# A change to a kernel

A Trainium2 kernel in raw Bass. Each change is traced through the code before it is run; then its result is given, and at the end why.

## The inputs

The reference program's inputs, by name, type and shape:

~~~text
x: float32 [8, 256, 256]
ctx_1024: float32 [8, 77, 256]
L0_xattn_Wq: float32 [256, 256]
L0_xattn_Wk: float32 [256, 256]
L0_xattn_Wv: float32 [256, 256]
L0_xattn_gate: float32 [1, 16, 1, 1]
L0_xattn_ln_g: float32 [256]
L0_xattn_ln_b: float32 [256]
L0_xattn_Wp: float32 [256, 256]
L0_xattn_bp: float32 [256]
L0_ffn_ln1_weight: float32 [256]
L0_ffn_ln1_bias: float32 [256]
L0_ffn_ln2_weight: float32 [256]
L0_ffn_ln2_bias: float32 [256]
L0_ffn_qkv_weight: float32 [384, 256]
L0_ffn_proj_weight: float32 [256, 256]
L0_ffn_router_weight: float32 [16, 256]
L0_ffn_moe_w1: float32 [16, 512, 256]
L0_ffn_moe_w2: float32 [16, 256, 512]
~~~

## The kernel

This version passes the check below. Parts that the changes do not touch are left out, as marked.

~~~python
from contextlib import ExitStack
import numpy as np
import concourse.bass as bass
import concourse.mybir as mybir
F32 = mybir.dt.float32
F16 = mybir.dt.float16
BF16 = mybir.dt.bfloat16
U32 = mybir.dt.uint32
ALU = mybir.AluOpType
ACT = mybir.ActivationFunctionType
AX = mybir.AxisListType
P = 128
B, N, DIM = 8, 256, 256
HALVES = N // P
CTX = 77
H, HD = 16, 16
KV_H = 4
REP = H // KV_H
SOFT = N + CTX - 1
CTX_SOFT = CTX - 1
KEYS = N + CTX
NT = B * N // P
E, TOP, FFN = 16, 2, 512
CAP = -(-B * N * TOP * 5 // (E * 4))
TRASH = E * CAP
EPS = 1e-5
SCALE = HD ** -0.5
QKV = (H + 2 * KV_H) * HD
PAIRS = H // 2
GROUP = 8
PARTS = 4
STACK = PARTS * HD
# ... lines 33 to 38 stand in the diff
    pass
def wait(eng, semaphore, value):
    if not isinstance(value, int) or value > 0:
        eng.wait_ge(semaphore, value)
def hold(eng, held, semaphore, value):
# ... lines 44 to 53 left out
def heads(ap):
    return ap.rearrange("p (h d) -> p h d", d=HD)
def cross_attention(nc, sb, sem, s):
    ps = s.ps
    xn = sb("xn", [P, HALVES, DIM])
    xct = sb("xct", [P, 2, KEYS])
    qh, ql = (sb(n, [P, 2, N], F16) for n in ("qh", "ql"))
    kh, kl = (sb(n, [P, 2, KEYS], F16) for n in ("kh", "kl"))
    qs = [sb(f"qs{i}", [ROWS, H, N], F16) for i in range(2)]
    ks = [sb(f"ks{i}", [ROWS, H, KEYS], F16) for i in range(2)]
    vh = [sb(f"vh{i}", [P, 3, H, VW], F16) for i in range(2)]
    vl = [sb(f"vl{i}", [P, 3, H, VW], F16) for i in range(2)]
    v0f = sb("v0f", [CTX, DIM])
    tv0 = [sb(f"tv0{i}", [P, DIM]) for i in range(2)]
    nmx = sb("nmx", [P, HALVES, H], F16)
    mrow = [sb(f"mrow{i}", [GROUP, N], F16) for i in range(2)]
    pf = [sb(f"pf{i}", [P, 3, 512]) for i in range(2)]
    ph = [sb(f"ph{i}", [P, 3, 512], F16) for i in range(2)]
    pl = [sb(f"pl{i}", [P, 3, 512], F16) for i in range(2)]
    rs = sb("rs", [P, HALVES, H])
    o32 = sb("o32", [P, HALVES, DIM])
    ob = sb("ob", [P, HALVES, DIM], BF16)
    z = sb("z", [P, HALVES, DIM])
    zt = sb("zt", [P, 2, N])
    bn_a, bn_c = (sb(n, [P, HALVES, 6]) for n in ("bn_a", "bn_c"))
    mv_a, mv_c = (sb(n, [P, HALVES, 2]) for n in ("mv_a", "mv_c"))
    ve_a, ve_c = (sb(n, [P, HALVES]) for n in ("ve_a", "ve_c"))
    rstd_a, rstd_c = (sb(n, [P, HALVES]) for n in ("rstd_a", "rstd_c"))
    init_done = sem("init_done")
    var_a, rstd_a_done, xn_done, bias_added = sem("var_a"), sem("rstd_a_done"), sem("xn_done"), sem("bias_added")
    xt_ps, xct_done = sem("xt_ps"), sem("xct_done")
    q_ps, k_ps, v_ps, v0_ps = sem("q_ps"), sem("k_ps"), sem("v_ps"), sem("v0_ps")
    q_hi, k_hi, v_hi, v0_done = sem("q_hi"), sem("k_hi"), sem("v_hi"), sem("v0_done")
    q_lo, k_lo, v_lo, tv0_done = sem("q_lo"), sem("k_lo"), sem("v_lo"), sem("tv0_done")
    stacked = sem("stacked")
# ... lines 89 to 95 stand in the diff
    qkv_ps, qkv_done = sem("qkv_ps"), sem("qkv_done")
    own_a, own_c, held_dve, held_pool = sem("own_a"), sem("own_c"), sem("held_dve"), sem("held_pool")
    STACK_DMAS = 2 * PARTS * 2
    with nc.Block() as block:
        @block.sync
        def _(sp):
            s.load_constants(sp)
            def stack_parts(b, par):
                def put(dst, src, rows):
                    for g in range(2):
                        for r in rows:
                            sp.dma_start(dst[r * HD:(r + 1) * HD, g * GROUP:(g + 1) * GROUP, :],
                                         src[:, g, :]).then_inc(stacked, 16)
                sp.wait_ge(q_hi, b + 1)
                put(qs[par], qh, (0, 1))
                sp.wait_ge(q_lo, b + 1)
                put(qs[par], ql, (2, 3))
                sp.wait_ge(k_hi, 2 * b + 2)
                put(ks[par], kh, (0, 2))
                sp.wait_ge(k_lo, 2 * b + 2)
                put(ks[par], kl, (1, 3))
            def put_maxima(b, par, g):
                sp.wait_ge(mrow_done, 2 * b + g + 1)
# ... lines 119 to 132 left out
        def _(pool):
            def init():
                for t in (0, 1):
                    pool.memset(vh[t][:], 1.0)
                    pool.memset(vl[t][:], 0.0)
# ... lines 138 to 140 left out
            def power(b, per, k, ready, ve, rstd, done):
                pool.wait_ge(ready, b * per + k + 1)
                pool.tensor_tensor(rstd[:], ve[:], s.minus_half[:, 0:HALVES], ALU.pow).then_inc(done, 1)
# ... lines 144 to 149 left out
            def hi(b, p):
                t = PAIRS * b + p
                if not (isinstance(b, int) and t < 2):
                    pool.wait_ge(pv, t - 1)
                hold(pool, held_pool, exped, 3 * t + 2)
                pool.tensor_scalar(ph[p % 2][:, 0:2, :], pf[p % 2][:, 0:2, :], 1.0, 0.0, ALU.mult,
                                   ALU.add).then_inc(p_hi, 1)
# ... lines 157 to 170 stand in the diff
            pool.wait_ge(s.const_in, s.N_CONST)
            iteration(None, 0, None)
            iteration(0, 1, None)
            with pool.Fori(0, (B - 2) // 2) as i:
                for odd in (0, 1):
                    n = 2 * i + 1 + odd
# ... lines 177 to 179 left out
        @block.tensor
        def _(pe):
            def transposes(src, bank):
                for f in range(2):
                    for t in range(HALVES):
# ... lines 185 to 233 stand in the diff
                    pe.wait_ge(mrow_done, 2 * a + 1)
                for e in range(2):
                    i = pe.matmul(ps[:, 3 + e, 0:SOFT], qs[par][0:STACK + 1, 2 * p + e, t * P:(t + 1) * P],
                                  ks[par][0:STACK + 1, 2 * p + e, 0:SOFT], start=True, stop=True)
                i.then_inc(max_ps, 1)
            def max_rows(a, g):
                pe.wait_ge(max_done, UNITS * a + (g + 1) * UNITS // 2)
                rows = ps[0:GROUP, 3, 0:P].bitcast(F16)
                for t in range(HALVES):
                    i = pe.transpose(rows[:, t * P:(t + 1) * P], nmx[:, t, g * GROUP:(g + 1) * GROUP],
                                     s.id16[:])
                i.then_inc(mrow_ps, 1)
            def score(b, par, p, e):
                t = PAIRS * b + p
                if e == 0 and p % 4 == 0:
                    pe.wait_ge(mrow_in[p // 4], 16 * (b + 1))
                h = 2 * p + e
                if not (isinstance(b, int) and t == 0):
                    pe.wait_ge(exped, 3 * t - 2 + e)
                for c in range(2):
                    i = pe.matmul(ps[:, e, c * N:(c + 1) * N], ks[par][:, h, c * P:(c + 1) * P],
                                  qs[par][:, h, :], start=True, stop=True)
                i.then_inc(scores, 1)
            def score_ctx(b, par, p):
                t = PAIRS * b + p
                if not (isinstance(b, int) and t == 0):
                    pe.wait_ge(exped, 3 * t)
                for e in range(2):
                    i = pe.matmul(ps[0:CTX_SOFT, 2, e * N:(e + 1) * N], ks[par][:, 2 * p + e, 2 * P:SOFT],
                                  qs[par][:, 2 * p + e, :], start=True, stop=True)
                i.then_inc(scores, 1)
# ... lines 265 to 271 stand in the diff
                for q in range(HALVES):
                    n = 0
                    for left, right in ((ph, vh), (ph, vl), (pl, vh)):
                        for c in range(3):
                            k = P if c < 2 else CTX_SOFT
                            slab, at = (e, c * N) if c < 2 else (2, e * N)
                            i = pe.matmul(ps[:, 5 + q, h * VW:(h + 1) * VW],
                                          left[p % 2][0:k, slab, at + q * P:at + (q + 1) * P],
                                          right[par][0:k, c, h, :], start=n == 0, stop=n == 8)
# ... lines 281 to 291 stand in the diff
                for t in range(HALVES):
                    for f in range(2):
                        i = pe.matmul(ps[:, 7, t * DIM:(t + 1) * DIM], zt[:, f, t * P:(t + 1) * P],
                                      s.wp_sb[:, f, :], start=f == 0, stop=f == 1)
                i.then_inc(wp_ps, 1)
            def y_t(c, a):
                pe.wait_ge(y_done, c + 1)
                if a is not None:
                    pe.wait_ge(tv0_done, a + 1)
                transposes(z, 7).then_inc(yt_ps, 1)
            def project_qkv(c, t):
                if t == 0:
                    pe.wait_ge(yt_done, 2 * c + 2)
                else:
                    pe.wait_ge(qkv_done, 2 * c + 2)
                for f in range(2):
                    i = pe.matmul(ps[:, 7, 0:QKV], zt[:, f, t * P:(t + 1) * P], s.wqkv_sb[:, f, :],
                                  start=f == 0, stop=f == 1)
                i.then_inc(qkv_ps, 1)
# ... lines 311 to 355 stand in the diff
            iteration(None, 0, None, 1)
            iteration(0, 1, None, 0)
            with pe.Fori(0, (B - 2) // 2) as i:
                for odd in (0, 1):
                    n = 2 * i + 1 + odd
                    iteration(n, n + 1, n - 1, 1 - odd)
            iteration(B - 1, None, B - 2, 1)
            iteration(None, None, B - 1, 0)
        @block.scalar
        def _(act):
            def copy(dst, src):
                return act.activation(dst, src, ACT.Copy)
# ... lines 368 to 388 stand in the diff
                copy(mrow[g][:], ps[0:GROUP, 3, 0:P].bitcast(F16)).then_inc(mrow_done, 1)
# ... lines 390 to 396 stand in the diff
                act.wait_ge(scores, 3 * t + 3)
                act.activation(pf[p % 2][0:CTX_SOFT, 2, :], ps[0:CTX_SOFT, 2, :], ACT.Exp,
                               scale=SCALE).then_inc(exped, 1)
            def affine(dst, gain, bias, done):
                for f in range(2):
                    act.activation(dst[:, f, :], ps[:, 7, f * N:(f + 1) * N], ACT.Identity,
                                   bias=bias[:, f:f + 1], scale=gain[:, f:f + 1]).then_inc(done, 1)
            def z_t(c):
                act.wait_ge(zt_ps, c + 1)
                affine(zt, s.g_sb, s.b_sb, zt_done)
            def y_t(c):
                act.wait_ge(yt_ps, c + 1)
                affine(zt, s.g1_sb, s.b1_sb, yt_done)
            def store_qkv(c, t):
                act.wait_ge(qkv_ps, 2 * c + t + 1)
                copy(s.qkv[:, HALVES * c + t, :], ps[:, 7, 0:QKV]).then_inc(qkv_done, 1)
# ... lines 413 to 439 stand in the diff
            act.wait_ge(s.tgate_done, 1)
            copy(s.gate_sb[:], s.tgate[:]).then_inc(qkv_done, 1)
            act.wait_ge(init_done, 2)
            iteration(None, 0, None, 1)
            iteration(0, 1, None, 0)
            with act.Fori(0, (B - 2) // 2) as i:
                for odd in (0, 1):
                    n = 2 * i + 1 + odd
                    iteration(n, n + 1, n - 1, 1 - odd)
# ... lines 449 to 451 left out
        def _(dve):
            A_STEPS, C_STEPS = 4, 15
            def moments(own, src, bn, mv, ve, ready):
                for t in range(HALVES):
                    own.step(dve.bn_stats(bn[:, t, :], src(t)))
                hold(dve, held_dve, own.semaphore, own.base + own.n)
                for t in range(HALVES):
                    own.step(dve.bn_aggr(mv[:, t, :], bn[:, t, :]))
                own.settle()
                dve.tensor_scalar(ve[:], mv[:, :, 1], EPS, None, ALU.add).then_inc(ready, 1)
            def center(dst, src, mv, rstd):
                for t in range(HALVES):
                    i = dve.tensor_scalar(dst(t), src(t), mv[:, t, 0:1], rstd[:, t:t + 1], ALU.subtract,
# ... lines 465 to 470 left out
            def norm_x(a):
                moments(Own(dve, own_a, A_STEPS * a), rows(s.x1, a), bn_a, mv_a, ve_a, var_a)
            def center_x(a):
                dve.wait_ge(rstd_a_done, a + 1)
# ... lines 475 to 493 stand in the diff
                dve.tensor_tensor(heads(tv0[par][:]), heads(ps[:, 7, 0:DIM]),
                                  s.tgate[:].unsqueeze(2).to_broadcast([P, H, HD]),
                                  ALU.mult).then_inc(tv0_done, 1)
            def max_unit(a, u):
                p, t = u // HALVES, u % HALVES
                dve.wait_ge(max_ps, UNITS * a + u + 1)
                dve.tensor_reduce(nmx[:, t, 2 * p:2 * p + 2], ps[:, 3:5, 0:SOFT], AX.X, ALU.max,
                                  negate=True).then_inc(max_done, 1)
            def lo(b, p):
                t = PAIRS * b + p
# ... lines 504 to 512 stand in the diff
                own.step(dve.reciprocal(rs[:], out[:, :, :, HD]))
                own.settle()
                for t in range(HALVES):
                    i = dve.tensor_tensor(heads(o32[:, t, :]), out[:, t, :, 0:HD],
                                          rs[:, t, :].unsqueeze(2).to_broadcast([P, H, HD]), ALU.mult)
                i.then_inc(pv_read, 1)
                dve.wait_ge(pv_read, c + 1)
                own.step(dve.tensor_tensor(ob[:], o32[:], tv0[par][:].unsqueeze(1).to_broadcast(
                    [P, HALVES, DIM]), ALU.add))
                own.settle()
                moments(own, part(ob), bn_c, mv_c, ve_c, var_c)
            def center_attended(c):
                dve.wait_ge(rstd_c_done, 3 * c + 1)
                center(part(z), part(ob), mv_c, rstd_c).then_inc(z_done, 1)
            def residual(own, c):
                dve.wait_ge(wp_ps, c + 1)
                dve.wait_ge(bias_added, c + 1)
                for t in range(HALVES):
                    i = dve.tensor_tensor(s.x1[:, HALVES * c + t, :], ps[:, 7, t * DIM:(t + 1) * DIM],
                                          s.x1[:, HALVES * c + t, :], ALU.add)
                i.then_inc(wp_read, 1)
                hold(dve, held_dve, wp_read, c + 1)
                moments(own, rows(s.x1, c), bn_c, mv_c, ve_c, var_c)
            def second_norm(own, c):
                dve.wait_ge(rstd_c_done, 3 * c + 2)
                own.step(center(rows(s.hid, c), rows(s.x1, c), mv_c, rstd_c))
                hold(dve, held_dve, own_c, own.base + own.n)
                moments(own, rows(s.hid, c), bn_c, mv_c, ve_c, var_c)
            def center_second(c):
                dve.wait_ge(rstd_c_done, 3 * c + 3)
                center(part(z), rows(s.hid, c), mv_c, rstd_c).then_inc(y_done, 1)
            def iteration(b, a, c, par):
# ... lines 545 to 581 stand in the diff
                dve.memset(qs[t][STACK:ROWS, :, :], 0.0)
                i = dve.memset(ks[t][STACK:ROWS, :, :], 1.0)
            i.then_inc(init_done, 1)
            dve.wait_ge(s.x_in[0], 16)
# ... lines 586 to 592 left out
            with dve.Fori(0, (B - 2) // 2) as i:
                for odd in (0, 1):
                    n = 2 * i + 1 + odd
                    iteration(n, n + 1, n - 1, 1 - odd)
            iteration(B - 1, None, B - 2, 1)
            iteration(None, None, B - 1, 0)
def second_attention(nc, sb, sem, s):
    ps = s.ps
    prod = [sb(f"prod{i}", [P, B, DIM]) for i in range(2)]
    sc = [sb(f"sc{i}", [P, B, B, H]) for i in range(HALVES)]
    red = [sb(f"red{i}", [P, B, H]) for i in range(HALVES)]
    inv = [sb(f"inv{i}", [P, B, H]) for i in range(HALVES)]
    ao = [sb(f"ao{i}", [P, B, DIM]) for i in range(HALVES)]
# ... lines 606 to 610 left out
    centered = [sb(f"centered{i}", [P, DIM]) for i in range(2)]
# ... lines 612 to 621 left out
    def score_product(eng, half, k, g, dst):
        n = B - k
        q = s.qkv[:, half::HALVES, g * REP * HD:(g + 1) * REP * HD][:, k:B, :]
        key = s.qkv[:, HALVES * k + half, H * HD + g * HD:H * HD + (g + 1) * HD]
        return eng.tensor_tensor(
            dst[:, 0:n, g * REP * HD:(g + 1) * REP * HD].rearrange("p q (r d) -> p q r d", d=HD),
            q.rearrange("p q (r d) -> p q r d", d=HD),
            key.unsqueeze(1).unsqueeze(1).to_broadcast([P, n, REP, HD]), ALU.mult)
    def value_product(eng, half, q, g, dst):
        n = q + 1
        at = (H + KV_H) * HD + g * HD
        v = s.qkv[:, half::HALVES, at:at + HD][:, 0:n, :]
        w = sc[half][:, q, 0:n, g * REP:(g + 1) * REP]
        return eng.tensor_tensor(
            dst[:, 0:n, g * REP * HD:(g + 1) * REP * HD].rearrange("p k (r d) -> p k r d", d=HD),
            w.unsqueeze(3).to_broadcast([P, n, REP, HD]),
            v.unsqueeze(2).to_broadcast([P, n, REP, HD]), ALU.mult)
    with nc.Block() as block:
# ... lines 640 to 669 left out
        def _(dve):
            own = Own(dve, own_d, 0)
            def round_(half, r):
# ... lines 673 to 678 left out
                if r < B:
                    q = B - r
                    dve.tensor_reduce(sc[half][:, r:B, r, :],
                                      prod[n % 2][:, 0:q, :].rearrange("p q (h d) -> p q h d", d=HD),
# ... lines 683 to 688 left out
            def softmax(half):
                by_key = sc[half][:].rearrange("p q k h -> p q h k")
                dve.wait_ge(prod_read, ROUNDS * half + B)
                own.step(dve.tensor_reduce(red[half][:], by_key, AX.X, ALU.max))
                own.settle()
                dve.tensor_tensor(sc[half][:], sc[half][:], red[half][:].unsqueeze(2).to_broadcast(
                    [P, B, B, H]), ALU.subtract).then_inc(shifted, 1)
                dve.wait_ge(exp_done, half + 1)
                own.step(dve.tensor_reduce(red[half][:], by_key, AX.X, ALU.add))
                own.settle()
                own.step(dve.reciprocal(inv[half][:], red[half][:]))
                own.settle()
                dve.tensor_tensor(sc[half][:], sc[half][:], inv[half][:].unsqueeze(2).to_broadcast(
                    [P, B, B, H]), ALU.mult).then_inc(weighted, 1)
                dve.wait_ge(weighted, half + 1)
            def hidden(half):
                for k in range(B):
                    t, n = HALVES * k + half, B * half + k
                    dve.wait_ge(proj_ps, n + 1)
                    dve.tensor_tensor(s.hid[:, t, :], ps[:, 2 + n % 2, 0:DIM], s.hid[:, t, :],
                                      ALU.add).then_inc(hid_done, 1)
                    dve.wait_ge(hid_done, n + 1)
                    own.step(dve.bn_stats(bn[:, k, :], s.hid[:, t, :]))
                own.settle()
                for k in range(B):
                    own.step(dve.bn_aggr(mv[half][:, k, :], bn[:, k, :]))
                own.settle()
                dve.tensor_scalar(ve[half][:], mv[half][:, :, 1], EPS, None, ALU.add).then_inc(var_d, 1)
                dve.wait_ge(rstd_done, half + 1)
                for k in range(B):
# ... lines 719 to 721 left out
                    dve.tensor_scalar(centered[n % 2][:], s.hid[:, t, :], mv[half][:, k, 0:1],
                                      rstd[half][:, k:k + 1], ALU.subtract,
# ... lines 724 to 749 left out
        def _(pe):
# ... lines 751 to 754 left out
            for half in range(HALVES):
                for k in range(B):
# ... lines 757 to 764 left out
                    for f in range(2):
                        i = pe.matmul(ps[:, 2 + n % 2, 0:DIM], aot[n % 2][:, f, :], s.wproj_sb[:, f, :],
# ... lines 767 to 780 left out
def route(nc, sb, sem, s):
    ps = s.ps
# ... lines 783 to 799 left out
    with nc.Block() as block:
# ... lines 801 to 812 left out
        def _(dve):
            own = Own(dve, own_e, 0)
            def do(*instructions):
                for i in instructions:
                    own.step(i)
                own.settle()
# ... lines 819 to 821 left out
            dve.tensor_tensor(probs[:], tiles(4), over_experts(mx), ALU.subtract).then_inc(shifted, 1)
# ... lines 823 to 837 left out
            for k in range(TOP):
# ... lines 839 to 846 left out
                do(dve.tensor_tensor(row[k][:], row[k][:], s.trash_sb[:, k, :], ALU.subtract),
# ... lines 848 to 852 left out
def run_experts(nc, sb, sem, s):
    ps = s.ps
    w1r = [sb(f"w1r{i}", [P, 2, FFN]) for i in range(2)]
    w2r = [sb(f"w2r{i}", [P, FFN // P, DIM]) for i in range(2)]
    xr = [sb(f"xr{i}", [P, len(EXPERT_TILES), DIM]) for i in range(2)]
    xt = [sb(f"xt{i}", [P, 2, CAP]) for i in range(2)]
    act_t = [sb(f"act_t{i}", [P, FFN // P, CAP]) for i in range(2)]
    y = [sb(f"y{i}", [P, len(EXPERT_TILES), DIM]) for i in range(2)]
    got = [[sb(f"got{k}{i}", [P, DIM]) for i in range(2)] for k in range(TOP)]
# ... lines 862 to 868 left out
    xt_ps, xt_done, up_ps, up_done, down_ps, y_done = (
# ... lines 870 to 874 left out
    with nc.Block() as block:
        @block.sync
        def _(sp):
# ... lines 878 to 895 left out
            with sp.Fori(0, (E - 2) // 2) as i:
                for par in (0, 1):
                    e = 2 * i + par
                    sp.wait_ge(xt_ps, e + 1)
# ... lines 900 to 929 left out
        def _(pe):
            def transposes(e, par):
                pe.wait_ge(rows_in[par], 32 * (e // 2 + 1) if isinstance(e, int) else 16 * (e - par) + 32)
                wait(pe, xt_done, 2 * e)
                for f in range(2):
                    for n, (at, m) in enumerate(EXPERT_TILES):
                        i = pe.transpose(ps[:, f, at:at + m], xr[par][0:m, n, f * P:(f + 1) * P],
                                         s.id32[0:m, 0:m])
                i.then_inc(xt_ps, 1)
# ... lines 939 to 948 left out
            def down(e, par):
                pe.wait_ge(up_done, F * e + F)
                for n, (at, m) in enumerate(EXPERT_TILES):
                    wait(pe, y_done, len(EXPERT_TILES) * (e - 1) + n + 1)
                    for j in range(F):
                        i = pe.matmul(ps[0:m, 4 + n, 0:DIM], act_t[par][:, j, at:at + m], w2r[par][:, j, :],
# ... lines 955 to 957 left out
            def expert(e, par, last=False):
                up(e, par)
                if not last:
# ... lines 961 to 968 left out
            expert(E - 1, 1, last=True)
# ... lines 970 to 980 left out
        def _(dve):
            def copy_xt(e, par):
                dve.wait_ge(xt_ps, e + 1)
                for f in range(2):
                    dve.tensor_copy(xt[par][:, f, :], ps[:, f, 0:CAP]).then_inc(xt_done, 1)
            def copy_y(e, par):
                wait(dve, y_out[par], 32 * (e // 2) if isinstance(e, int) else 16 * (e - par))
                for n, (at, m) in enumerate(EXPERT_TILES):
                    dve.wait_ge(down_ps, len(EXPERT_TILES) * e + n + 1)
                    dve.tensor_copy(y[par][0:m, n, :], ps[0:m, 4 + n, 0:DIM]).then_inc(y_done, 1)
            def expert(e, par, last=False):
                if not last:
# ... lines 993 to 1001 left out
            expert(E - 1, 1, last=True)
            own = Own(dve, own_f, 0)
            for t in range(NT):
                dve.wait_ge(gathered[t % 2], 16 * TOP * (t // 2 + 1))
                own.step(dve.scalar_tensor_tensor(s.x1[:, t, :], got[0][t % 2][:], s.gates[0][:, t:t + 1],
                                                  s.x1[:, t, :], ALU.mult, ALU.add))
                own.settle()
                dve.scalar_tensor_tensor(s.x1[:, t, :], got[1][t % 2][:], s.gates[1][:, t:t + 1],
                                         s.x1[:, t, :], ALU.mult, ALU.add).then_inc(weighed, 1)
def bass_xattn_moe(nc, x, ctx_t, wq, wk, wv, gate, ln_g, ln_b, wp, bp, ln1_w, ln1_b, ln2_w, ln2_b,
                   wqkv, wproj, wrouter, w1, w2, ident, before, ctx0_row, experts, expert_base,
                   trash_rows, out):
    with ExitStack() as whole:
# ... lines 1015 to 1019 left out
        def sem(name):
            return whole.enter_context(nc.semaphore(name))
        sb = allocator(whole)
        s.ps = whole.enter_context(nc.psum_tensor("ps", [P, 8, 512], F32))
        s.slots_dram = nc.dram_tensor("expert_slots", (TRASH + TOP * NT * P, DIM), F32).ap()
        s.ffn_dram = nc.dram_tensor("expert_results", (E * CAP, DIM), F32).ap()
        s.w1, s.w2 = w1, w2
        s.out_rows = out.rearrange("b (h p) d -> (b h) p d", p=P)
        s.x1 = sb("x1", [P, NT, DIM])
        s.hid = sb("hid", [P, NT, DIM])
        s.id32 = sb("id32", [P, P])
        s.minus_half = sb("minus_half", [P, NT])
        s.wproj_sb = sb("wproj_sb", [P, 2, DIM])
        s.wr_sb = sb("wr_sb", [P, 2, E])
        s.w2n_sb, s.b2n_sb = sb("w2n_sb", [P, DIM]), sb("b2n_sb", [P, DIM])
# ... lines 1035 to 1045 left out
        with ExitStack() as first:
            sb = allocator(first)
            s.zeros = sb("zeros", [P, 4 * DIM])
            s.id16 = sb("id16", [P, P], F16)
            s.wq_sb, s.wk_sb, s.wv_sb, s.wp_sb = (
                sb(n, [P, 2, DIM]) for n in ("wq_sb", "wk_sb", "wv_sb", "wp_sb"))
            s.wqkv_sb = sb("wqkv_sb", [P, 2, QKV])
            s.g_sb, s.b_sb, s.g1_sb, s.b1_sb = (sb(n, [P, 2]) for n in ("g_sb", "b_sb", "g1_sb", "b1_sb"))
            s.bp_sb = sb("bp_sb", [P, DIM])
            s.gate_sb, s.tgate = sb("gate_sb", [P, H]), sb("tgate", [P, H])
            s.ctx0_sb = sb("ctx0_sb", [CTX, P])
            s.ctx_sb = sb("ctx_sb", [P, B, 2, CTX])
            early = [(s.id32, ident), (s.ctx_sb, ctx_t), (s.wq_sb, wq), (s.wk_sb, wk), (s.wv_sb, wv),
# ... lines 1059 to 1085 left out
        s.ln2 = whole.enter_context(nc.sbuf_tensor("ln2", [P, NT, DIM], F32))
# ... lines 1087 to 1090 left out
        with ExitStack() as last:
            run_experts(nc, allocator(last), sem, s)
# ... lines 1093 to 1095 left out
def kernel(**inputs):
# ... lines 1097 to 1101 left out
    def by_head_dim(w):
        return w.reshape(DIM, 2, GROUP, HD).transpose(0, 1, 3, 2).reshape(DIM, DIM)
# ... lines 1104 to 1106 left out
    ctx0_row = np.zeros((CTX, P), np.float32)
    ctx0_row[CTX - 1] = 1.0
    before = np.stack([np.triu(np.ones((P, P), np.float32), 1), np.ones((P, P), np.float32)], axis=1)
    trash = (TRASH + np.arange(TOP * NT * P, dtype=np.float32).reshape(TOP, NT, P)).transpose(2, 0, 1)
    arrays = {
        "x": a["x"],
        "ctx_t": ctx.reshape(B, CTX, 2, P).transpose(3, 0, 2, 1),
# ... lines 1114 to 1148 left out
~~~

## The check

Each version is built for the chip and then run in the instruction-level simulator with its race detector on. The run must end, and the outputs must be finite and agree with the reference within bounds. A version can fail by a data race, a semaphore race, a deadlock, NaN or inf, wrong values, a read of memory that it has not written, or a refusal by the build. The simulator fills memory that was never written with NaN and refuses most reads of bytes that still belong to an earlier tile. The race detector takes semaphore waits and drains, with what follows from them, as order. Queue order serves between TensorE's matmuls and transposes, except in the row-tile case below; on another engine it does not order a compute instruction's write after an earlier compute instruction's read, whatever the distance. It also counts as data races, when nothing orders them, two engines on one PSUM bank and 32-partition quadrant, reads included; two matmuls from different row tiles of one tiling mode into one bank and quadrant; and two Pool instructions in which different Q7 cores both read or both write the same 16 partitions, the cores being counted from each operand's start partition. A wait on an engine's compute instruction covers its earlier compute instructions. Most reads of SBUF or PSUM bytes last written under another tensor's name are refused, padding included.

## Change 1, to the kernel above

~~~diff
--- before.py
+++ after.py
@@ -33,6 +33,8 @@
 ROWS = STACK + 2
 VW = HD + 1
 UNITS = PAIRS * HALVES
+OWN_UNITS = {0: range(8, 11), 1: range(11, 13), 2: range(13, 16)}
+NEXT_UNITS = {4: range(0, 2), 5: range(2, 5), 6: range(5, 8)}
 MASKED = -1e30
 EXPERT_TILES = [(s, min(P, CAP - s)) for s in range(0, CAP, P)]
 class Shared:
@@ -89,7 +91,8 @@
     max_ps, max_done = sem("max_ps"), sem("max_done")
     mrow_ps, mrow_done = sem("mrow_ps"), sem("mrow_done")
     mrow_in = [sem("mrow_in0"), sem("mrow_in1")]
-    scores, exped, p_hi, p_lo, pv = sem("scores"), sem("exped"), sem("p_hi"), sem("p_lo"), sem("pv")
+    scores, exped, p_hi, p_lo, ctx_lo, pv = (
+        sem("scores"), sem("exped"), sem("p_hi"), sem("p_lo"), sem("ctx_lo"), sem("pv"))
     pv_read, var_c, rstd_c_done = sem("pv_read"), sem("var_c"), sem("rstd_c_done")
     z_done, zt_ps, zt_done = sem("z_done"), sem("zt_ps"), sem("zt_done")
     wp_ps, wp_read, y_done, yt_ps, yt_done = sem("wp_ps"), sem("wp_read"), sem("y_done"), sem("yt_ps"), sem("yt_done")
@@ -157,14 +160,17 @@
                 hold(pool, held_pool, exped, 3 * t + 3)
                 pool.tensor_scalar(ph[p % 2][0:CTX_SOFT, 2, :], pf[p % 2][0:CTX_SOFT, 2, :], 1.0, 0.0,
                                    ALU.mult, ALU.add).then_inc(p_hi, 1)
+                pool.wait_ge(p_hi, 2 * t + 2)
+                pool.tensor_tensor(pl[p % 2][0:CTX_SOFT, 2, :], pf[p % 2][0:CTX_SOFT, 2, :],
+                                   ph[p % 2][0:CTX_SOFT, 2, :], ALU.subtract).then_inc(ctx_lo, 1)
             def iteration(b, a, c):
                 for p in range(PAIRS):
+                    if p == 0 and a is not None:
+                        power(a, 1, 0, var_a, ve_a, rstd_a, rstd_a_done)
+                    if c is not None and p in (1, 3, 4):
+                        power(c, 3, {1: 0, 3: 1, 4: 2}[p], var_c, ve_c, rstd_c, rstd_c_done)
                     if b is not None:
                         hi(b, p)
-                    if p == 0 and a is not None:
-                        power(a, 1, 0, var_a, ve_a, rstd_a, rstd_a_done)
-                    if c is not None and p in (0, 2, 3):
-                        power(c, 3, {0: 0, 2: 1, 3: 2}[p], var_c, ve_c, rstd_c, rstd_c_done)
                     if p == 1 and a is not None:
                         add_bias(a)
             init()
@@ -185,49 +191,54 @@
                         i = pe.transpose(ps[:, bank, f * N + t * P:f * N + (t + 1) * P],
                                          src[:, t, f * P:(f + 1) * P], s.id32[:])
                 return i
-            def x_t(a):
+            def x_t(a, c):
                 pe.wait_ge(xn_done, a + 1)
-                wait(pe, mrow_done, 2 * a)
-                transposes(xn, 3).then_inc(xt_ps, 1)
+                if c is not None:
+                    pe.wait_ge(qkv_done, 2 * c + 1)
+                else:
+                    wait(pe, tv0_done, a)
+                transposes(xn, 7).then_inc(xt_ps, 1)
             def project_q(a):
                 pe.wait_ge(xct_done, 2 * a + 2)
-                wait(pe, max_done, UNITS * a)
                 for g in range(2):
                     for f in range(2):
-                        i = pe.matmul(ps[:, 4, g * N:(g + 1) * N], s.wq_sb[:, f, g * P:(g + 1) * P],
+                        i = pe.matmul(ps[:, 7, g * N:(g + 1) * N], s.wq_sb[:, f, g * P:(g + 1) * P],
                                       xct[:, f, 0:N], start=f == 0, stop=f == 1)
                 i.then_inc(q_ps, 1)
             def project_k(a, g):
-                if g == 1:
+                if g == 0:
                     pe.wait_ge(q_lo, a + 1)
+                else:
+                    pe.wait_ge(k_lo, 2 * a + 1)
                 for f in range(2):
-                    i = pe.matmul(ps[:, 3 + g, 0:KEYS], s.wk_sb[:, f, g * P:(g + 1) * P],
+                    i = pe.matmul(ps[:, 7, 0:KEYS], s.wk_sb[:, f, g * P:(g + 1) * P],
                                   xct[:, f, :], start=f == 0, stop=f == 1)
                 i.then_inc(k_ps, 1)
-            def project_v(a):
-                pe.wait_ge(k_lo, 2 * a + 1)
-                for c in range(2):
-                    for f in range(2):
-                        i = pe.matmul(ps[:, 3, c * DIM:(c + 1) * DIM], xct[:, f, c * P:(c + 1) * P],
-                                      s.wv_sb[:, f, :], start=f == 0, stop=f == 1)
-                i.then_inc(v_ps, 1)
-                pe.wait_ge(k_lo, 2 * a + 2)
-                for f in range(2):
-                    i = pe.matmul(ps[0:CTX, 4, 0:DIM], xct[:, f, N:KEYS], s.wv_sb[:, f, :],
-                                  start=f == 0, stop=f == 1)
-                i.then_inc(v_ps, 1)
-            def spread_v0(a, c):
-                pe.wait_ge(v0_done, a + 1)
+            def project_v(a, c):
                 if c is not None:
                     pe.wait_ge(wp_read, c + 1)
                 else:
-                    wait(pe, tv0_done, a)
+                    pe.wait_ge(k_lo, 2 * a + 2)
+                for n in range(2):
+                    for f in range(2):
+                        i = pe.matmul(ps[:, 7, n * DIM:(n + 1) * DIM], xct[:, f, n * P:(n + 1) * P],
+                                      s.wv_sb[:, f, :], start=f == 0, stop=f == 1)
+                i.then_inc(v_ps, 1)
+            def project_ctx_v(a):
+                pe.wait_ge(v_lo, 2 * a + 1)
+                for f in range(2):
+                    i = pe.matmul(ps[0:CTX, 7, 0:DIM], xct[:, f, N:KEYS], s.wv_sb[:, f, :],
+                                  start=f == 0, stop=f == 1)
+                i.then_inc(v_ps, 1)
+            def spread_v0(a):
+                pe.wait_ge(v0_done, a + 1)
+                pe.wait_ge(v_lo, 2 * a + 2)
                 pe.matmul(ps[:, 7, 0:DIM], s.ctx0_sb[:], v0f[:], start=True, stop=True).then_inc(v0_ps, 1)
             def max_unit(a, par, u):
                 p, t = u // HALVES, u % HALVES
                 if u == 0:
                     pe.wait_ge(stacked, 16 * STACK_DMAS * (a + 1))
-                    pe.wait_ge(v_lo, 2 * a + 2)
+                    wait(pe, mrow_done, 2 * a)
                 else:
                     pe.wait_ge(max_done, UNITS * a + u)
                 if u == UNITS // 2:
@@ -265,7 +276,8 @@
             def values(b, par, p, e):
                 t = PAIRS * b + p
                 if e == 0:
-                    pe.wait_ge(p_lo, 2 * t + 2)
+                    pe.wait_ge(p_lo, t + 1)
+                    pe.wait_ge(ctx_lo, t + 1)
                     if p == 0:
                         wait(pe, pv_read, b)
                 h = 2 * p + e
@@ -281,11 +293,12 @@
                             n += 1
                 if e == 1:
                     i.then_inc(pv, 1)
-            def z_t(c, last):
+            def z_t(c, a):
                 pe.wait_ge(z_done, c + 1)
-                pe.wait_ge(qkv_done, 2 * c + 1)
-                if not last:
-                    pe.wait_ge(tv0_done, c + 2)
+                if a is not None:
+                    pe.wait_ge(k_lo, 2 * a + 2)
+                else:
+                    pe.wait_ge(qkv_done, 2 * c + 1)
                 transposes(z, 7).then_inc(zt_ps, 1)
             def project_out(c):
                 pe.wait_ge(zt_done, 2 * c + 2)
@@ -311,45 +324,56 @@
             def iteration(b, a, c, par):
                 odd = 1 - par
                 for p in range(PAIRS):
-                    unit = [4 * (p - 4) + k for k in range(4)] if a is not None and p >= 4 else []
-                    if p == 6 and a is not None:
+                    units = []
+                    if b is not None and p in OWN_UNITS:
+                        units = [(b, par, u) for u in OWN_UNITS[p]]
+                    if a is not None and p in NEXT_UNITS:
+                        units = [(a, odd, u) for u in NEXT_UNITS[p]]
+                    def unit():
+                        if units:
+                            max_unit(*units.pop(0))
+                    if p == 3 and b is not None:
+                        max_rows(b, 1)
+                    if p == 7 and a is not None:
                         max_rows(a, 0)
+                    if b is not None:
+                        score(b, par, p, 0)
+                        score(b, par, p, 1)
+                        score_ctx(b, par, p)
+                    unit()
+                    if a is not None:
+                        if p == 0:
+                            x_t(a, c)
+                        if p == 1:
+                            project_q(a)
+                        if p == 2:
+                            project_k(a, 1)
+                        if p == 4:
+                            project_ctx_v(a)
+                    if c is not None:
+                        if p == 3:
+                            project_out(c)
+                        if p == 5:
+                            y_t(c, a)
+                        if p in (6, 7):
+                            project_qkv(c, p - 6)
+                    unit()
                     for e in range(2):
-                        if unit:
-                            max_unit(a, odd, unit[e])
-                        if b is not None:
-                            score(b, par, p, e)
-                    if b is not None:
-                        score_ctx(b, par, p)
-                    for e in range(2):
-                        if unit:
-                            max_unit(a, odd, unit[2 + e])
                         if p == 0 and c is not None:
                             values(c, odd, PAIRS - 1, e)
                         elif p > 0 and b is not None:
                             values(b, par, p - 1, e)
-                    if p == 1:
-                        if a is not None:
-                            x_t(a)
-                        if c is not None:
-                            z_t(c, b is None)
-                    if p == 2:
-                        if a is not None:
-                            project_q(a)
-                            project_k(a, 0)
-                        if c is not None:
-                            project_out(c)
-                        if a is not None:
-                            project_k(a, 1)
+                        if e == 0:
+                            unit()
+                    if p == 1 and a is not None:
+                        project_k(a, 0)
+                    if p == 2 and c is not None:
+                        z_t(c, a)
                     if p == 3 and a is not None:
-                        project_v(a)
-                        spread_v0(a, c)
-                    if c is not None and p == 4:
-                        y_t(c, a)
-                    if c is not None and p in (5, 6):
-                        project_qkv(c, p - 5)
-                if a is not None:
-                    max_rows(a, 1)
+                        project_v(a, c)
+                    if p == 4 and a is not None:
+                        spread_v0(a)
+                    assert not units
             pe.wait_ge(init_done, 2)
             pe.wait_ge(s.const_in, s.N_CONST)
             pe.wait_ge(s.id16_done, 1)
@@ -368,21 +392,22 @@
             def x_t(a):
                 copy(xct[:, :, N:KEYS], s.ctx_sb[:, a, :, :]).then_inc(xct_done, 1)
                 act.wait_ge(xt_ps, a + 1)
-                copy(xct[:, :, 0:N], ps[:, 3, :].rearrange("p (f n) -> p f n", f=2)).then_inc(xct_done, 1)
+                copy(xct[:, :, 0:N], ps[:, 7, :].rearrange("p (f n) -> p f n", f=2)).then_inc(xct_done, 1)
             def split_q(a):
                 wait(act, stacked, 16 * STACK_DMAS * a)
                 act.wait_ge(q_ps, a + 1)
-                copy(qh[:], ps[:, 4, :].rearrange("p (g n) -> p g n", g=2)).then_inc(q_hi, 1)
+                copy(qh[:], ps[:, 7, :].rearrange("p (g n) -> p g n", g=2)).then_inc(q_hi, 1)
             def split_k(a, g):
                 act.wait_ge(k_ps, 2 * a + g + 1)
-                copy(kh[:, g, :], ps[:, 3 + g, 0:KEYS]).then_inc(k_hi, 1)
+                copy(kh[:, g, :], ps[:, 7, 0:KEYS]).then_inc(k_hi, 1)
             def split_v(a, par):
                 act.wait_ge(v_ps, 2 * a + 1)
                 copy(vh[par][:, 0:2, :, 0:HD],
-                     ps[:, 3, :].rearrange("p (c h d) -> p c h d", c=2, h=H)).then_inc(v_hi, 1)
+                     ps[:, 7, :].rearrange("p (c h d) -> p c h d", c=2, h=H)).then_inc(v_hi, 1)
+            def split_ctx_v(a, par):
                 act.wait_ge(v_ps, 2 * a + 2)
-                copy(v0f[:], ps[0:CTX, 4, 0:DIM]).then_inc(v0_done, 1)
-                copy(vh[par][0:CTX, 2, :, 0:HD], heads(ps[0:CTX, 4, 0:DIM])).then_inc(v_hi, 1)
+                copy(v0f[:], ps[0:CTX, 7, 0:DIM]).then_inc(v0_done, 1)
+                copy(vh[par][0:CTX, 2, :, 0:HD], heads(ps[0:CTX, 7, 0:DIM])).then_inc(v_hi, 1)
             def max_rows(a, g):
                 act.wait_ge(mrow_ps, 2 * a + g + 1)
                 wait(act, mrow_in[g], 16 * a)
@@ -390,7 +415,8 @@
             def exponentials(b, p):
                 t = PAIRS * b + p
                 if not (isinstance(b, int) and t < 2):
-                    act.wait_ge(p_lo, 2 * t - 2)
+                    act.wait_ge(p_lo, t - 1)
+                    act.wait_ge(ctx_lo, t - 1)
                 for e in range(2):
                     act.wait_ge(scores, 3 * t + e + 1)
                     act.activation(pf[p % 2][:, e, :], ps[:, e, :], ACT.Exp, scale=SCALE).then_inc(exped, 1)
@@ -413,27 +439,31 @@
             def iteration(b, a, c, par):
                 odd = 1 - par
                 for p in range(PAIRS):
-                    if p == 6 and a is not None:
+                    if p == 3 and b is not None:
+                        max_rows(b, 1)
+                    if p == 7 and a is not None:
                         max_rows(a, 0)
                     if b is not None:
                         exponentials(b, p)
-                    if p == 1:
-                        if a is not None:
+                    if a is not None:
+                        if p == 0:
                             x_t(a)
-                        if c is not None:
+                        if p == 1:
+                            split_q(a)
+                            split_k(a, 0)
+                        if p == 2:
+                            split_k(a, 1)
+                        if p == 4:
+                            split_v(a, odd)
+                            split_ctx_v(a, odd)
+                    if c is not None:
+                        if p == 3:
                             z_t(c)
-                    if p == 2 and a is not None:
-                        split_q(a)
-                        split_k(a, 0)
-                        split_k(a, 1)
-                    if p == 3 and a is not None:
-                        split_v(a, odd)
-                    if c is not None and p == 4:
-                        y_t(c)
-                    if c is not None and p in (5, 6):
-                        store_qkv(c, p - 5)
-                if a is not None:
-                    max_rows(a, 1)
+                        if p == 6:
+                            y_t(c)
+                            store_qkv(c, 0)
+                        if p == 7:
+                            store_qkv(c, 1)
             act.wait_ge(s.const_in, s.N_CONST)
             copy(s.id16[:], s.id32[:]).then_inc(s.id16_done, 1)
             act.activation(s.tgate[:], s.gate_sb[:], ACT.Tanh).then_inc(s.tgate_done, 1)
@@ -475,19 +505,20 @@
                 center(part(xn), rows(s.x1, a), mv_a, rstd_a).then_inc(xn_done, 1)
             def split_q(a):
                 dve.wait_ge(q_hi, a + 1)
-                dve.tensor_tensor(ql[:], ps[:, 4, :].rearrange("p (g n) -> p g n", g=2), qh[:],
+                dve.tensor_tensor(ql[:], ps[:, 7, :].rearrange("p (g n) -> p g n", g=2), qh[:],
                                   ALU.subtract).then_inc(q_lo, 1)
             def split_k(a, g):
                 dve.wait_ge(k_hi, 2 * a + g + 1)
-                dve.tensor_tensor(kl[:, g, :], ps[:, 3 + g, 0:KEYS], kh[:, g, :],
+                dve.tensor_tensor(kl[:, g, :], ps[:, 7, 0:KEYS], kh[:, g, :],
                                   ALU.subtract).then_inc(k_lo, 1)
             def split_v(a, par):
                 dve.wait_ge(v_hi, 2 * a + 1)
                 dve.tensor_tensor(vl[par][:, 0:2, :, 0:HD],
-                                  ps[:, 3, :].rearrange("p (c h d) -> p c h d", c=2, h=H),
+                                  ps[:, 7, :].rearrange("p (c h d) -> p c h d", c=2, h=H),
                                   vh[par][:, 0:2, :, 0:HD], ALU.subtract).then_inc(v_lo, 1)
+            def split_ctx_v(a, par):
                 dve.wait_ge(v_hi, 2 * a + 2)
-                dve.tensor_tensor(vl[par][0:CTX, 2, :, 0:HD], heads(ps[0:CTX, 4, 0:DIM]),
+                dve.tensor_tensor(vl[par][0:CTX, 2, :, 0:HD], heads(ps[0:CTX, 7, 0:DIM]),
                                   vh[par][0:CTX, 2, :, 0:HD], ALU.subtract).then_inc(v_lo, 1)
             def gate_v0(a, par):
                 dve.wait_ge(v0_ps, a + 1)
@@ -504,9 +535,6 @@
                 dve.wait_ge(p_hi, 2 * t + 1)
                 dve.tensor_tensor(pl[p % 2][:, 0:2, :], pf[p % 2][:, 0:2, :], ph[p % 2][:, 0:2, :],
                                   ALU.subtract).then_inc(p_lo, 1)
-                dve.wait_ge(p_hi, 2 * t + 2)
-                dve.tensor_tensor(pl[p % 2][0:CTX_SOFT, 2, :], pf[p % 2][0:CTX_SOFT, 2, :],
-                                  ph[p % 2][0:CTX_SOFT, 2, :], ALU.subtract).then_inc(p_lo, 1)
             def attended(own, c, par):
                 dve.wait_ge(pv, PAIRS * c + PAIRS)
                 out = ps[:, 5:7, 0:H * VW].rearrange("p q (h w) -> p q h w", w=VW)
@@ -545,37 +573,51 @@
                 odd = 1 - par
                 own = Own(dve, own_c, C_STEPS * c) if c is not None else None
                 for p in range(PAIRS):
-                    if p == 0:
-                        if a is not None:
-                            norm_x(a)
+                    units = []
+                    if b is not None and p in OWN_UNITS:
+                        units = [(b, u) for u in OWN_UNITS[p]]
+                    if a is not None and p in NEXT_UNITS:
+                        units = [(a, u) for u in NEXT_UNITS[p]]
+                    def unit():
+                        if units:
+                            max_unit(*units.pop(0))
+                    if p == 0 and a is not None:
+                        norm_x(a)
+                    if p == 0 and c is not None:
+                        lo(c, PAIRS - 1)
+                    elif p > 0 and b is not None:
+                        lo(b, p - 1)
+                    unit()
+                    if p == 0 and a is not None:
+                        center_x(a)
+                    if p == 1:
                         if c is not None:
                             attended(own, c, odd)
-                    if p == 2:
                         if a is not None:
                             split_q(a)
-                            split_k(a, 0)
-                        if c is not None:
-                            residual(own, c)
-                        if a is not None:
-                            split_k(a, 1)
-                    if p == 3:
+                    if p == 2 and c is not None:
+                        center_attended(c)
+                    unit()
+                    if p == 1 and a is not None:
+                        split_k(a, 0)
+                    if p == 2 and a is not None:
+                        split_k(a, 1)
+                    if p == 3 and c is not None:
+                        residual(own, c)
+                    if p == 4:
                         if a is not None:
                             split_v(a, odd)
+                        if c is not None:
+                            second_norm(own, c)
+                        if a is not None:
+                            split_ctx_v(a, odd)
+                    if p == 5:
+                        if a is not None:
                             gate_v0(a, odd)
                         if c is not None:
-                            second_norm(own, c)
-                    if p >= 4 and a is not None:
-                        for k in range(4):
-                            max_unit(a, 4 * (p - 4) + k)
-                    if b is not None:
-                        lo(b, p)
-                    if p == 0:
-                        if a is not None:
-                            center_x(a)
-                        if c is not None:
-                            center_attended(c)
-                    if p == 3 and c is not None:
-                        center_second(c)
+                            center_second(c)
+                    unit()
+                    assert not units
                 if own is not None:
                     assert own.n == C_STEPS, own.n
             for t in (0, 1):
~~~

### Trace

1. The diff, hunk by hunk.
 - Constants: `OWN_UNITS` gives units 8-10, 11-12, 13-15 to p = 0, 1, 2 of the batch's own iteration; `NEXT_UNITS` gives 0-1, 2-4, 5-7 to p = 4, 5, 6 of the iteration before.
 - Semaphores: `ctx_lo` is new.
 - Pool: the context subtract into `pl[..][0:CTX_SOFT, 2, :]` moves here from DVE; `power` goes before `hi`, for c at p = 1, 3, 4.
 - PE stages: `x_t`, `project_q`, `project_k`, `project_v` leave banks 3 and 4 for bank 7; `project_ctx_v` is split off; waits change in `spread_v0`, `max_unit` u = 0, `values` and `z_t`.
 - PE `iteration`: new interleaving, with three `unit()` places per p.
 - ACT: reads move to bank 7, `split_ctx_v` appears, `exponentials` waits on `p_lo` and `ctx_lo`, the order is new.
 - DVE: the same bank move, `lo` loses its context part, and `iteration` has its own three `unit()` places.

2. Counts of `p_lo` and `ctx_lo`. Each now rises once per pair. `values` waits `p_lo` t + 1 and `ctx_lo` t + 1, both meaning pair t. `exponentials` waits t - 1, which is pair t - 2, the previous user of `pf[p % 2]`. The Pool subtract follows `pool.wait_ge(p_hi, 2 * t + 2)`, so `ph` is complete, and `pf` slab 2 is covered by the hold on `exped` 3t + 3. Its operands are SBUF only, start at partition 0 and belong to one pair. `pl` is free because `hi` waits `pv` t - 1. Consistent.

3. Bank 7, PE order in one iteration: x_t(a), q(a), k(a,0), k(a,1), z_t(c), project_out(c), project_v(a), ctx_v(a), spread_v0(a), y_t(c), qkv(c,0), qkv(c,1). The guards are, in turn: `xct_done` 2a + 2 for q; `q_lo` a + 1; `k_lo` 2a + 1; `k_lo` 2a + 2; `zt_done` 2c + 2; `wp_read` c + 1; `v_lo` 2a + 1; `v_lo` 2a + 2 with `v0_done`; `tv0_done` a + 1; `yt_done`; `qkv_done` 2c + 2. Each names the last reader of the preceding content. The `lo` waits also cover the ACT copy, since DVE waits the matching `hi` first.

4. Does x_t(2, c = 0) cover the DVE read of bank 7 in `gate_v0(1)`? It waits `qkv_done` 1, already met by the gate copy on ACT. But it also waits `xn_done` 3, set by `center_x(2)`, which DVE issues after `gate_v0(1)`, and a wait on an engine's compute instruction covers its earlier compute instructions. Closed by `pe.wait_ge(xn_done, a + 1)`.

5. Banks 3 and 4 now hold only max units and the `max_rows` transposes. Unit 0 waits `mrow_done` 2a, unit 8 waits `mrow_done` 2a + 1, the others the previous `max_done`. Parity: `iteration(None, 0, None, 1)` has odd = 0, so batch 0 uses `qs[0]`; `iteration(0, 1, None, 0)` passes par = 0 for its own units. Consistent.

6. Next the interleaving, because PE and DVE each place units among blocking stages. In both functions `unit()` pops the front of a list, at three places per p.
 - PE: first after `score_ctx`; second after the a and c stages; third inside the `values` loop after e = 0.
 - DVE: first after `lo`; second after `center_attended`; third at the end, after the `if p == 4` and `if p == 5` blocks.

7. Trip p = 0 of a middle iteration. PE: unit 8, `x_t(a)`, unit 9, values(c, 7, 0), unit 10. DVE: lo(c, 7), unit 8, `center_x(a)`, unit 9, unit 10. `x_t` needs `xn_done` from `center_x`, which stands between the same two units on DVE. No cycle.

8. Trips p = 1 and p = 2.
 - p = 1, PE: unit 11, project_q, unit 12, values(b, 0), k(a,0). DVE: lo(b, 0), unit 11, attended, split_q, unit 12, split_k(a,0). values(b, 0) needs `pv_read` from attended, and k(a,0) needs `q_lo`; both precede unit 12 on DVE.
 - p = 2, PE: unit 13, k(a,1), unit 14, values e = 0, unit 15, z_t. DVE: lo(b, 1), unit 13, center_attended, unit 14, split_k(a,1), unit 15. k(a,1) waits `k_lo` 2a + 1, met at p = 1.
 No cycle at either.

9. Trip p = 4 in the very first iteration, b = None, a = 0, c = None, `units` = [0, 1] on both engines.
 - At p = 3 PE issued `project_v(0, None)` after `k_lo` 2; `v_ps` becomes 1 and ACT's `split_v(0, 0)` at p = 4 raises `v_hi` to 1.
 - PE at p = 4: the first `unit()` is `max_unit(0, 0, 0)`, raising `max_ps` to 1. Then `project_ctx_v(0)`, whose first line is `pe.wait_ge(v_lo, 2 * a + 1)`, that is `v_lo` >= 1. Only after it comes the second `unit()`, unit 1, which would raise `max_ps` to 2.
 - DVE at p = 4: the first `unit()` waits `max_ps` 1, is met, and raises `max_done` to 1. The p = 0, 1, 2 blocks do not apply. The second `unit()` is `max_unit(0, 1)`: `dve.wait_ge(max_ps, UNITS * a + u + 1)` = 2. Only below it stands `if p == 4: ... split_v(a, odd)`, the increment that takes `v_lo` from 0 to 1.

10. Is there another source for either count? `v_lo` is incremented in `split_v` and `split_ctx_v`, both on DVE and both after that second `unit()`. `max_ps` is incremented only in PE's `max_unit`, unit 1 being behind the blocked wait. Could the engine run past a wait? The PE reordering that the Trainium skill's TensorE page describes only pulls LDWEIGHTS ahead of in-flight matmuls; matmuls keep program order. Raw Bass issues each engine's stream as written. PE therefore holds at `v_lo` >= 1 with unit 1 behind it, and DVE holds at `max_ps` >= 2 with `split_v` behind it.

11. Does unit 0 itself get through? It needs `stacked` for batch 0, which depends on `q_hi`, `q_lo`, `k_hi`, `k_lo`, all produced by p = 2. Whether lines left out delay those DMAs does not matter: if unit 0 also stalled, the result would still be a hang. Nothing after p = 4 can release the pair.

12. p = 5, briefly, with c present. PE: unit 2, `y_t(c, a)`, unit 3. DVE: unit 2, unit 3, then `gate_v0` and `center_second`. `y_t` waits `y_done` and `tv0_done`, both produced after unit 3 on DVE. This is the same crossing, reached only in later iterations.

13. Weighing. The bank 7 chain, the counts and the parity hold. The crossing in step 9 depends on no timing: it occurs in the first iteration for batch 0 on every schedule, before any exponential or output. No data race was found ahead of it. The forecast is a deadlock between `project_ctx_v` on the tensor engine and the second max unit of p = 4 on the vector engine.

Verdict before the run: it deadlocks (chance of passing: 3 in 100).

### Result

The version deadlocked.

~~~text
DeadlockException: Deadlock detected!
simulate(): machine quiescent with 41 timeline(s) still parked — deadlock:
  core 0 I-229: parked on SemWait { wait: SyncWait { sync_type: semaphore, id: 109, ant_name: Some("var_a"), wait_mode: sem_ge_imm, wait_value: Some(2), wait_reg: None }, receive_overhead_ns: 35 }
  core 0 I-3026: parked on SemWait { wait: SyncWait { sync_type: semaphore, id: 117, ant_name: Some("v_ps"), wait_mode: sem_ge_imm, wait_value: Some(2), wait_reg: None }, receive_overhead_ns: 8 }
  core 0 I-3668: parked on SemWait { wait: SyncWait { sync_type: semaphore, id: 128, ant_name: Some("max_ps"), wait_mode: sem_ge_imm, wait_value: Some(2), wait_reg: None }, receive_overhead_ns: 7 }
[cut]
~~~

## Trying a fix

Step 9 found it. The message's max_ps 2 is DVE at unit 1. Its v_ps 2 is ACT in split_ctx_v(0), awaiting project_ctx_v; var_a 2 is Pool awaiting norm_x(1). PE's v_lo wait lies in the cut part. Step 12 gives the same slip at p = 5.

~~~diff
--- before.py
+++ after.py
@@ -598,9 +598,4 @@
                     if p == 2 and c is not None:
                         center_attended(c)
-                    unit()
-                    if p == 1 and a is not None:
-                        split_k(a, 0)
-                    if p == 2 and a is not None:
-                        split_k(a, 1)
                     if p == 3 and c is not None:
                         residual(own, c)
@@ -617,4 +612,9 @@
                         if c is not None:
                             center_second(c)
+                    unit()
+                    if p == 1 and a is not None:
+                        split_k(a, 0)
+                    if p == 2 and a is not None:
+                        split_k(a, 1)
                     unit()
                     assert not units
~~~

DVE now runs split_v before unit 1, and gate_v0 and center_second before unit 3, matching the second unit place on PE. The split_k calls stay behind units 12 and 14; project_k(a, 0) follows unit 12 on PE. Own-step counts and the order of units are unchanged. The remaining risk is a race or stall in later iterations, or in left-out Sync lines, that the first-iteration deadlock hid. Chance of passing: 85 in 100.

The patched version passed the check.

The pass bears out the crossing of step 9 and, since later iterations also ran to the end, the order chosen at p = 5; the patched version was not run on a chip. The patch cures both crossings and keeps the interleaving. At p = 4 only `split_v` had to move; `second_norm` and `split_ctx_v` now also precede unit 1. At p = 5, placing `y_t` after the units on PE is an alternative.

## Why change 1 failed

The rule comes from the code: each engine issues its stream in order, so a wait must not stand ahead of an increment that the other engine has to receive before it can make the increment this wait needs. A chip would hang too; the Trainium skill's page on debugging hangs lists an unsatisfiable set of semaphore waits as a cause.

Before the change, `split_v` and `gate_v0` stood at p = 3, ahead of every unit, and `y_t` followed all units of p = 4.

The trace in hindsight. The forecast of the trace was right, for the right cause. Steps 9 and 10 decided it, and they hold. Step 12 omits unit 4, since p = 5 has units 2, 3 and 4, but its crossing of `y_t` with unit 3 is correct; the failing run stopped before reaching it, and the patched version does not have it. Step 11 touched left-out lines for the `stacked` DMAs; DVE parked past unit 0 settles that unit 0 was produced and consumed. The stopped run could not test the guards of steps 2 to 5 to the end; the patched version leaves those guards as they were, and it passed with the race detector on.

To carry over. When a change interleaves numbered work units with other stages on two engines that hand results to each other, write both streams side by side for each trip. Check that every increment a stage waits for stands, on the other engine, before the wait for the next unit that this stage holds back.
